# A change to a kernel

A Trainium2 kernel in Tile for eight cores. Each change is traced through the code before it is run; then its result is given, and at the end why.

## The inputs

From the reference program:

~~~python
kernel_name = 'mk_seq_postln_d2_jaxref_r4_5e042b'
~~~

The reference program's inputs, by name, type and shape, before any split over the cores:

~~~text
L0_attn_x: bfloat16 [8, 512, 256]
L0_attn_Wq: bfloat16 [256, 256]
L0_attn_bq: bfloat16 [256]
L0_attn_Wk: bfloat16 [256, 256]
L0_attn_bk: bfloat16 [256]
L0_attn_Wv: bfloat16 [256, 256]
L0_attn_bv: bfloat16 [256]
L0_attn_Wo: bfloat16 [256, 256]
L0_attn_bo: bfloat16 [256]
L0_attn_gamma: bfloat16 [256]
L0_attn_beta: bfloat16 [256]
L0_ffn_weight: bfloat16 [256, 256]
L1_attn_Wq: bfloat16 [256, 256]
L1_attn_Wkv: bfloat16 [128, 256]
L1_attn_Wproj: bfloat16 [256, 256]
L1_ffn_q_w: bfloat16 [1024, 256]
L1_ffn_k_w: bfloat16 [1024, 256]
L1_ffn_v_w: bfloat16 [64, 256, 128]
L1_ffn_o_w: bfloat16 [64, 128, 256]
L1_ffn_sel_v_w: bfloat16 [64, 256]
L1_ffn_sel_o_w: bfloat16 [64, 256]
L1_ffn_route_scale: bfloat16 [1]
~~~

## The kernel

This version passes the check below. Lines that stand in the diff are not repeated here, as marked.

~~~python
import heapq
import math
from contextlib import ExitStack as _Stack
import ml_dtypes
import numpy as np
from concourse import mybir
BF = mybir.dt.bfloat16
F32 = mybir.dt.float32
ALU = mybir.AluOpType
ACT = mybir.ActivationFunctionType
AX = mybir.AxisListType
NT = 4
CORES = ("core_a", "core_b", "hbm")
def input_shard_spec():
    return {"L0_attn_x": (CORES, None, None)}
def _const_tables():
    ident = np.eye(128, dtype=np.float32)
    p = np.arange(128)
    even = ((p // 16) % 2 == 0).astype(np.float32)
    masks = np.stack([even, 1.0 - even], axis=1)
    theta = 1.0 / 10000.0 ** (np.arange(0, 16, 2, dtype=np.float32) / 16)
    fr = np.arange(512, dtype=np.float32)[:, None] * theta[None, :]
    cos = np.concatenate([np.cos(fr), np.cos(fr)], axis=1)
# ... lines 24 to 34 stand in the diff
        tc.sbuf_pool(name="persist", bufs=1) as pp,
        tc.sbuf_pool(name="work", bufs=2) as wp,
        tc.tile_pool(name="dscr", bufs=1, space=_dram()) as dp,
        _Stack() as ltk,
        _Stack() as stk,
        tc.tile_pool(name="psc", bufs=3, space=_psum()) as psc,
        tc.tile_pool(name="pmm", bufs=3, space=_psum()) as pmm,
        tc.tile_pool(name="poa", bufs=2, space=_psum()) as poa,
    ):
        ep = stk.enter_context(tc.tile_pool(name="early", bufs=1))
        def mm():
            return pmm.tile([128, 512], F32, tag="mm", name="mm")
        def mmb():
            return pmm.tile([128, 1024], BF, tag="mm", name="mmb")
# ... lines 49 to 55 stand in the diff
        cs = consts[:, 130:].rearrange("p (n k) -> p n k", n=NT)
        def wload(name, eng, pool=None):
            w = ins[name]
            t = (pool or ep).tile([128, w.shape[0] // 128, w.shape[1]], BF, name=name + "_sb")
# ... lines 60 to 66 stand in the diff
            Y.dma_start(out=bq[:], in_=ins["L0_attn_bq"].rearrange("(k p o) -> p k o", p=128, o=1))
            bk = ep.tile([128, 2, 1], BF, name="bk")
# ... lines 69 to 85 stand in the diff
        Y.dma_start(out=sel_n[64:128, :], in_=ins["L1_ffn_sel_o_w"][:, :])
        qw_n = wload("L1_ffn_q_w", Y)
        kw_n = wload("L1_ffn_k_w", Y)
        vw = pp.tile([128, 64, 2, 128], BF, name="vw")
# ... lines 90 to 96 stand in the diff
        G.memset(ones[:], 1.0)
        ones_b = pp.tile([128, 128], BF, name="ones_b")
        G.memset(ones_b[:], 1.0)
        def tpose(dst_slices, src_slices, evac):
            n = len(src_slices)
            ps = mmb()
            for j, s in enumerate(src_slices):
                T.transpose(ps[:, 128 * j:128 * j + 128], s, ident)
            evac(dst_slices, ps[:, 0:128 * n])
        def vcopy(o, i):
            V.tensor_copy(o, i)
        def scopy(o, i):
            S.copy(o, i)
        rden_all = pp.tile([128, NT, 40], F32, name="rden_all")
        xT = ep.tile([128, 2, 512], BF, name="xT")
        for c in range(2):
            tpose(xT[:, c, :], [x_sb[:, n, 128 * c:128 * c + 128] for n in range(NT)], vcopy)
        xb = ep.tile([128, NT, 256], F32, name="xb")
        q0T = ep.tile([128, 2, 512], BF, name="q0T")
        k0T = ep.tile([128, 2, 2, 512], BF, name="k0T")
        v0 = ep.tile([128, NT, 16, 17], BF, name="v0")
        G.memset(v0[:, :, :, 16:17], 1.0)
        for c in range(2):
            ps = mm()
            for k in range(2):
                T.matmul(ps[:], lhsT=wq0[:, k, 128 * c:128 * c + 128], rhs=xT[:, k, :], start=k == 0, stop=k == 1)
            S.activation(q0T[:, c, :], ps[:], ACT.Identity, bias=bq[:, c, :])
            ps = mm()
            for k in range(2):
# ... lines 126 to 131 stand in the diff
                for k in range(2):
# ... lines 133 to 143 stand in the diff
        selT = ep.tile([128, 2, 128], BF, name="selT")
        qwT = ep.tile([128, 2, 1024], BF, name="qwT")
        kwT = ep.tile([128, 2, 1024], BF, name="kwT")
        tsc = pp.tile([128, 3], F32, name="tsc")
        def g_tern():
# ... lines 149 to 187 stand in the diff
            mv = wp.tile([128, 2], F32, tag="mv", bufs=4, name="mv")
            V.bn_aggr(mv[:], st[:])
            rstd = wp.tile([128, 1], F32, tag="rstd", bufs=4, name="rstd")
            S.activation(rstd[:], mv[:, 1:2], ACT.Ln, bias=eps_t[:])
            S.activation(rstd[:], rstd[:], ACT.Exp, scale=-0.5)
            return mv, rstd
        def ln_apply(dst, src, mv, rstd):
            V.tensor_scalar(out=dst, in0=src, scalar1=mv[:, 0:1], scalar2=rstd[:], op0=ALU.subtract, op1=ALU.mult)
        def ln_apply_act(dst, src, mv, rstd):
            nb = wp.tile([128, 1], F32, tag="nb", bufs=4, name="nb")
            V.tensor_scalar(out=nb[:], in0=mv[:, 0:1], scalar1=rstd[:], scalar2=-1.0, op0=ALU.mult, op1=ALU.mult)
            S.activation(dst, src, ACT.Identity, scale=rstd[:], bias=nb[:])
        def tr_tok(src, tag):
            t = wp.tile([128, 2, 128], BF, tag=tag, name=tag)
            tpose(t[:].rearrange("p c n -> p (c n)"), [src[:, 0:128], src[:, 128:256]], vcopy)
            return t
        k1T = ep.tile([128, NT, 128], BF, name="k1T")
        v1 = ep.tile([128, NT, 4, 17], BF, name="v1")
        G.memset(v1[:, :, :, 16:17], 1.0)
        qpad = [ep.tile([128, 4, 4, 32], BF, name=f"qpad{i}") for i in range(2)]
        kpad = [ep.tile([128, 4, 32], BF, name=f"kpad{i}") for i in range(2)]
        for i in range(2):
            G.memset(qpad[i][:], 0.0)
            G.memset(kpad[i][:], 0.0)
        x3 = pp.tile([128, NT, 256], F32, name="x3")
        x3T = pp.tile([128, 2, 512], BF, name="x3T")
        qfT = pp.tile([128, 8, 512], BF, name="qfT")
        kfT = pp.tile([128, 8, 512], BF, name="kfT")
# ... lines 216 to 222 stand in the diff
            for c in range(2):
                for par in range(2):
                    p0 = ep.tile([128, 4, 4, 128], BF, tag="p0", bufs=5, name="p0")
                    p0s[c, par] = p0
                    for rg in range(4):
                        sc = psc.tile([128, 512], F32, tag="sc", name="sc")
                        for j in range(nk):
                            T.matmul(sc[:, 128 * j:128 * j + 128],
                                     lhsT=k0T[32 * rg:32 * rg + 32, c, par, 128 * j:128 * j + 128],
                                     rhs=q0T[32 * rg:32 * rg + 32, c, 128 * i:128 * i + 128],
# ... lines 233 to 243 stand in the diff
                    for rg in range(4):
                        h = c * 8 + rg * 2 + par
# ... lines 246 to 299 stand in the diff
            S.copy(v1[:, i, :, 0:16], ps[:, 320:384].rearrange("p (h d) -> p h d", d=16))
# ... lines 301 to 312 stand in the diff
            rb = wp.tile([128, 20, 16], BF, tag="rb", name="rb")
# ... lines 314 to 335 stand in the diff
            for g in range(4):
                p1 = ep.tile([128, 2, 4, 128], BF, tag="p1", bufs=6, name="p1")
                p1s.append(p1)
                for jj, j in enumerate(js):
                    sc = psc.tile([128, 512], F32, tag="sc", name="sc")
                    T.matmul(sc[:], lhsT=k1T[32 * g:32 * g + 32, j, :],
                             rhs=qT[32 * g:32 * g + 32, :, :], start=True, stop=True)
                    S.activation(p1[:, jj].rearrange("p r t -> p (r t)"), sc[:], ACT.Exp, scale=0.25)
                    if j == i:
                        pat, base, cm = [[0, 4], [1, 128]], 0, -1
                    else:
# ... lines 347 to 354 stand in the diff
                    h = g * 4 + r
# ... lines 356 to 396 stand in the diff
            S.activation(pe[:].rearrange("p g e -> p (g e)"), ps[:, 0:128], ACT.Exp, scale=-1.0)
            m1 = wp.tile([128, 16], F32, tag="m1", name="m1")
            V.tensor_reduce(out=m1[:], in_=lg[:], axis=AX.X, op=ALU.max)
            eq = wp.tile([128, 16, 8], F32, tag="eq", name="eq")
            V.tensor_tensor(out=eq[:], in0=lg[:], in1=m1[:].unsqueeze(2).to_broadcast([128, 16, 8]), op=ALU.is_ge)
            l2 = wp.tile([128, 16, 8], F32, tag="l2", name="l2")
            V.scalar_tensor_tensor(out=l2[:], in0=eq[:], scalar=-3e38, in1=lg[:], op0=ALU.mult, op1=ALU.add)
# ... lines 404 to 410 stand in the diff
            sm = wp.tile([128, 16], F32, tag="sm", name="sm")
            V.tensor_reduce(out=sm[:], in_=eq[:], axis=AX.X, op=ALU.add)
            V.tensor_scalar(out=sm[:], in0=sm[:], scalar1=1e-9, scalar2=None, op0=ALU.max)
            V.reciprocal(sm[:], sm[:])
# ... lines 415 to 427 stand in the diff
                    for h in range(4):
                        for k in range(2):
# ... lines 430 to 485 stand in the diff
                    for j in range(2):
# ... lines 487 to 541 stand in the diff
def _dram():
    from concourse import bass
    return bass.MemoryType.DRAM
~~~

## The check

Each version is built for the chip and then run in the instruction-level simulator with its race detector on. The run must end, and the outputs must be finite and agree with the reference within bounds. A version can fail by a data race, a semaphore race, a deadlock, NaN or inf, wrong values, a read of memory that it has not written, or a refusal by the build. The simulator fills memory that was never written with NaN and refuses most reads of bytes that still belong to an earlier tile. Tile gives a tile its slot at its first write; tiles of one tag take their slots in the order in which the code first writes them, while other ready work may be reordered; a deadlock over slots is found when the kernel is built.

## Change 1, to the kernel above

~~~diff
--- before.py
+++ after.py
@@ -24,11 +24,43 @@
     sin = np.concatenate([-np.sin(fr), np.sin(fr)], axis=1)
     cs = np.concatenate([cos, sin], axis=1).reshape(NT, 128, 32).transpose(1, 0, 2).reshape(128, NT * 32)
     return np.concatenate([ident, masks, cs], axis=1).astype(ml_dtypes.bfloat16)
+class _Plan:
+    def __init__(self):
+        self.free = {}
+        self.begin(0.0)
+    def begin(self, t):
+        self.cur, self.end, self.last, self.top = t, {}, None, t
+    def op(self, eng, dur):
+        t = self.cur + (0.12 if self.last not in (None, eng) else 0.0)
+        t = max(t, self.free.get(eng, 0.0)) + dur
+        self.free[eng] = self.end[eng] = self.cur = t
+        self.last = eng
+        self.top = max(self.top, t)
+class _Eng:
+    RATE = {"V": 0.85, "S": 0.84, "G": 0.85, "T": 0.52}
+    BASE = {"V": 0.07, "S": 0.08, "G": 0.15, "T": 0.0}
+    def __init__(self, plan, eng, name):
+        self._p, self._e, self._n = plan, eng, name
+    def __getattr__(self, m):
+        f = getattr(self._e, m)
+        def call(*a, **k):
+            o = k.get("out", a[0] if a else None)
+            n = math.prod(o.shape[1:])
+            d = self.BASE[self._n] + n * self.RATE[self._n] / 1000
+            if m == "reciprocal":
+                d *= 8
+            if m == "partition_broadcast":
+                d = 0.9
+            self._p.op(self._n, max(d, 0.03))
+            return f(*a, **k)
+        return call
 def kernel(tc, ins, outs):
     nc = tc.nc
+    plan = _Plan()
     out = outs[0]
     ins = {k: v[tuple(slice(None) for _ in v.shape)] for k, v in ins.items()}
-    V, S, G, T, Y = nc.vector, nc.scalar, nc.gpsimd, nc.tensor, nc.sync
+    V, S, G, T = (_Eng(plan, e, n) for e, n in ((nc.vector, "V"), (nc.scalar, "S"), (nc.gpsimd, "G"), (nc.tensor, "T")))
+    Y, SQ, GQ = nc.sync, nc.scalar, nc.gpsimd
     consts_np = _const_tables()
     consts_d = nc.inline_tensor(consts_np, name="ktab")
     with (
@@ -49,7 +81,7 @@
         x_sb = ep.tile([128, NT, 256], BF, name="x_sb")
         Y.dma_start(out=x_sb[:], in_=ins["L0_attn_x"][0].rearrange("(n p) d -> p n d", p=128))
         consts = pp.tile([128, consts_np.shape[1]], BF, name="consts")
-        S.dma_start(out=consts[:], in_=consts_d[:, :])
+        SQ.dma_start(out=consts[:], in_=consts_d[:, :])
         ident = consts[:, 0:128]
         mask_e = consts[:, 128:129]
         mask_o = consts[:, 129:130]
@@ -60,7 +92,7 @@
             eng.dma_start(out=t[:], in_=w.rearrange("(k p) n -> p k n", p=128))
             return t
         wq0 = wload("L0_attn_Wq", Y)
-        wk0 = wload("L0_attn_Wk", S)
+        wk0 = wload("L0_attn_Wk", SQ)
         wv0 = wload("L0_attn_Wv", Y)
         with nc.allow_non_contiguous_dma(reason="small bias columns"):
             bq = ep.tile([128, 2, 1], BF, name="bq")
@@ -69,17 +101,17 @@
             Y.dma_start(out=bk[:], in_=ins["L0_attn_bk"].rearrange("(k p o) -> p k o", p=128, o=1))
         rows = ep.tile([128, 4, 256], BF, name="rows")
         G.memset(rows[:, 1, :], 0.0)
-        G.dma_start(out=rows[0:1, 1, :], in_=ins["L0_attn_bo"].unsqueeze(0))
+        GQ.dma_start(out=rows[0:1, 1, :], in_=ins["L0_attn_bo"].unsqueeze(0))
         bo_row = rows[:, 1, :]
         for j, nm in ((0, "L0_attn_bv"), (2, "L0_attn_gamma"), (3, "L0_attn_beta")):
-            G.dma_start(out=rows[:, j, :], in_=ins[nm].unsqueeze(0).to_broadcast([128, 256]))
+            GQ.dma_start(out=rows[:, j, :], in_=ins[nm].unsqueeze(0).to_broadcast([128, 256]))
         bv_b, _, gam_b, bet_b = (rows[:, j, :] for j in range(4))
         rs_b = pp.tile([128, 1], BF, name="rs_b")
-        G.dma_start(out=rs_b[:], in_=ins["L1_ffn_route_scale"].unsqueeze(0).to_broadcast([128, 1]))
+        GQ.dma_start(out=rs_b[:], in_=ins["L1_ffn_route_scale"].unsqueeze(0).to_broadcast([128, 1]))
         wo0 = wload("L0_attn_Wo", Y)
-        wt_n = wload("L0_ffn_weight", S)
+        wt_n = wload("L0_ffn_weight", SQ)
         wq1_n = wload("L1_attn_Wq", Y)
-        wkv1_n = wload("L1_attn_Wkv", S)
+        wkv1_n = wload("L1_attn_Wkv", SQ)
         wp1_n = wload("L1_attn_Wproj", Y)
         sel_n = ep.tile([128, 256], BF, name="sel_n")
         Y.dma_start(out=sel_n[0:64, :], in_=ins["L1_ffn_sel_v_w"][:, :])
@@ -90,7 +122,7 @@
         vsrc = ins["L1_ffn_v_w"].rearrange("e (k p) n -> p e k n", p=128)
         for h in range(8):
             Y.dma_start(out=vw[:, 8 * h:8 * h + 8], in_=vsrc[:, 8 * h:8 * h + 8])
-        S.preload_act_table_set("natural_log_exp_and_others")
+        SQ.preload_act_table_set("natural_log_exp_and_others")
         eps_t = pp.tile([128, 1], F32, name="eps_t")
         G.memset(eps_t[:], 1e-5)
         ones = pp.tile([128, 128], F32, name="ones")
@@ -126,6 +158,10 @@
                 T.matmul(ps[:], lhsT=wk0[:, k, 128 * c:128 * c + 128], rhs=xT[:, k, :], start=k == 0, stop=k == 1)
             V.tensor_scalar(out=k0T[:, c, 0, :], in0=ps[:], scalar1=bk[:, c, :], scalar2=mask_e, op0=ALU.add, op1=ALU.mult)
             V.tensor_scalar(out=k0T[:, c, 1, :], in0=ps[:], scalar1=bk[:, c, :], scalar2=mask_o, op0=ALU.add, op1=ALU.mult)
+        flags = set()
+        def need(f):
+            while f not in flags:
+                yield 0.5
         def g_v0():
             for n in range(NT):
                 ps = mm()
@@ -133,11 +169,13 @@
                     T.matmul(ps[:, 0:256], lhsT=xT[:, k, 128 * n:128 * n + 128], rhs=wv0[:, k, :], start=k == 0, stop=k == 1)
                 V.tensor_tensor(out=v0[:, n, :, 0:16], in0=ps[:, 0:256].rearrange("p (h d) -> p h d", h=16),
                                 in1=bv_b.rearrange("p (h d) -> p h d", h=16), op=ALU.add)
-                yield 1.0
+                flags.add(("v0", n))
+                yield 0.2
         def g_xb():
             for n in range(NT):
                 G.tensor_tensor(out=xb[:, n], in0=x_sb[:, n], in1=bet_b, op=ALU.add)
-                yield 3.0
+                flags.add(("xb", n))
+                yield 0.2
         ternT = ep.tile([128, 2, 256], BF, name="ternT")
         wqkv1T = ep.tile([128, 2, 384], BF, name="wqkv1T")
         wp1T = ep.tile([128, 2, 256], BF, name="wp1T")
@@ -149,39 +187,42 @@
             wabs = ep.tile([128, 512], BF, tag="wabs", name="wabs")
             asum = ep.tile([128, 1], F32, name="asum")
             S.activation(wabs[:], wt_n[:].rearrange("p k n -> p (k n)"), ACT.Abs, accum_out=asum[:])
-            yield 1.0
+            yield 0.2
             ps = mm()
             T.matmul(ps[:, 0:1], lhsT=ones[:], rhs=asum[:], start=True, stop=True)
             V.tensor_scalar(out=tsc[:, 0:1], in0=ps[:, 0:1], scalar1=1.0 / 65536.0, scalar2=1e-5, op0=ALU.mult, op1=ALU.max)
             V.tensor_scalar(out=tsc[:, 1:2], in0=tsc[:, 0:1], scalar1=0.5, scalar2=None, op0=ALU.mult)
             V.tensor_scalar(out=tsc[:, 2:3], in0=tsc[:, 0:1], scalar1=-0.5, scalar2=None, op0=ALU.mult)
-            yield 1.0
+            yield 0.2
             tern = ep.tile([128, 2, 256], BF, name="tern")
             tneg = ep.tile([128, 2, 256], BF, tag="tneg", name="tneg")
             V.tensor_scalar(out=tneg[:], in0=wt_n[:], scalar1=tsc[:, 2:3], scalar2=None, op0=ALU.is_lt)
             V.tensor_scalar(out=tern[:], in0=wt_n[:], scalar1=tsc[:, 1:2], scalar2=None, op0=ALU.is_gt)
             V.tensor_tensor(out=tern[:], in0=tern[:], in1=tneg[:], op=ALU.subtract)
-            yield 2.0
+            yield 0.2
             for c in range(2):
                 tpose(ternT[:, c, :], [tern[:, r, 128 * c:128 * c + 128] for r in range(2)], vcopy)
-                yield 1.0
+                yield 0.2
+            flags.add("tern")
         def g_w1():
             for c in range(2):
                 tpose(wqkv1T[:, c, :], [wq1_n[:, 0, 128 * c:128 * c + 128], wq1_n[:, 1, 128 * c:128 * c + 128],
                                         wkv1_n[:, 0, 128 * c:128 * c + 128]], scopy)
-                yield 1.0
+                yield 0.2
             for c in range(2):
                 tpose(wp1T[:, c, :], [wp1_n[:, r, 128 * c:128 * c + 128] for r in range(2)], scopy)
-                yield 1.0
+                yield 0.2
             tpose(selT[:].rearrange("p c n -> p (c n)"), [sel_n[:, 0:128], sel_n[:, 128:256]], scopy)
-            yield 1.0
+            flags.add("w1")
+            yield 0.2
         def g_wqk():
             for dst, src in ((kwT, kw_n), (qwT, qw_n)):
                 for c in range(2):
                     for r0 in (0, 4):
                         tpose(dst[:, c, 128 * r0:128 * r0 + 512],
                               [src[:, r, 128 * c:128 * c + 128] for r in range(r0, r0 + 4)], scopy)
-                        yield 1.0
+                        yield 0.2
+            flags.add("wqk")
         def ln_stats(src):
             st = wp.tile([128, 6], F32, tag="st", bufs=4, name="st")
             V.bn_stats(st[:], src)
@@ -216,7 +257,7 @@
         vf = pp.tile([128, NT, 8, 129], BF, name="vf")
         G.memset(vf[:, :, :, 128:129], 1.0)
         gT = pp.tile([128, 512], BF, name="gT")
-        god = dp.tile([2, 64, 256], BF, name="god")
+        god = dp.tile([NT, 128, 128], BF, name="god")
         def g_main(i):
             nk = i + 1
             p0s = {}
@@ -233,11 +274,12 @@
                                      start=True, stop=True)
                         S.activation(p0[:, rg, 0:nk, :], sc[:, 0:128 * nk].rearrange("p (j t) -> p j t", t=128),
                                      ACT.Exp, scale=0.25)
-                        yield 0.06 + 0.107 * nk
+                        yield "T"
                     G.affine_select(out=p0[:, :, i, :], in_=p0[:, :, i, :],
                                     pattern=[[0, 4], [1, 128]], compare_op=ALU.is_ge, fill=0.0,
                                     base=0, channel_multiplier=-1)
-            yield 0.8
+            yield 0.2
+            yield from need(("v0", i))
             av = mm()
             for c in range(2):
                 for par in range(2):
@@ -246,54 +288,57 @@
                         for j in range(nk):
                             T.matmul(av[:, 17 * h:17 * h + 17], lhsT=p0s[c, par][:, rg, j, :], rhs=v0[:, j, h, :],
                                      start=j == 0, stop=j == nk - 1)
-            yield 0.5 + 0.4 * nk
+            yield 0.2
             avv = av[:, 0:272].rearrange("p (h d) -> p h d", d=17)
             rd = rden_all[:, i, 0:16]
             V.reciprocal(rd.unsqueeze(2), avv[:, :, 16:17])
             o = wp.tile([128, 16, 16], BF, tag="o0", name="o0")
             V.tensor_tensor(out=o[:], in0=avv[:, :, 0:16], in1=rd.unsqueeze(2).to_broadcast([128, 16, 16]), op=ALU.mult)
-            yield 1.0
+            yield 0.2
             oT = tr_tok(o[:].rearrange("p h d -> p (h d)"), "o0T")
-            yield 0.8
+            yield 0.2
             ps = mm()
             for k in range(2):
                 T.matmul(ps[:, 0:256], lhsT=oT[:, k, :], rhs=wo0[:, k, :], start=k == 0, stop=False)
             T.matmul(ps[:, 0:256], lhsT=ones_b[:], rhs=bo_row, start=False, stop=True)
-            yield 0.7
+            yield 0.2
             mv, rstd = ln_stats(ps[:, 0:256])
             y = wp.tile([128, 256], F32, tag="y0", name="y0")
             V.scalar_tensor_tensor(out=y[:], in0=ps[:, 0:256], scalar=mv[:, 0:1], in1=gam_b, op0=ALU.subtract, op1=ALU.mult)
-            yield 1.2
+            yield 0.2
+            yield from need(("xb", i))
             pre = wp.tile([128, 256], F32, tag="pre", name="pre")
             V.scalar_tensor_tensor(out=pre[:], in0=y[:], scalar=rstd[:], in1=xb[:, i, :], op0=ALU.mult, op1=ALU.add)
             mv, rstd = ln_stats(pre[:])
-            yield 1.6
+            yield 0.2
             x1 = wp.tile([128, 256], BF, tag="x1", name="x1")
             ln_apply(x1[:], pre[:], mv, rstd)
             x1r = wp.tile([128, 256], F32, tag="x1r", name="x1r")
             ln_apply_act(x1r[:], pre[:], mv, rstd)
-            yield 0.5
+            yield 0.2
             x1T = tr_tok(x1[:], "x1T")
-            yield 0.8
+            yield from need("tern")
+            yield 0.2
             ps = mm()
             for k in range(2):
                 T.matmul(ps[:, 0:256], lhsT=x1T[:, k, :], rhs=ternT[:, k, :], start=k == 0, stop=k == 1)
-            yield 0.6
+            yield 0.2
             pre = wp.tile([128, 256], F32, tag="pre", name="pre")
             V.scalar_tensor_tensor(out=pre[:], in0=ps[:, 0:256], scalar=tsc[:, 0:1], in1=x1r[:], op0=ALU.mult, op1=ALU.add)
             mv, rstd = ln_stats(pre[:])
-            yield 1.6
+            yield 0.2
             x2 = wp.tile([128, 256], BF, tag="x2", name="x2")
             ln_apply(x2[:], pre[:], mv, rstd)
             x2r = wp.tile([128, 256], F32, tag="x2r", name="x2r")
             ln_apply_act(x2r[:], pre[:], mv, rstd)
-            yield 0.5
+            yield 0.2
             x2T = tr_tok(x2[:], "x2T")
-            yield 0.8
+            yield from need("w1")
+            yield 0.2
             ps = mm()
             for k in range(2):
                 T.matmul(ps[:, 0:384], lhsT=x2T[:, k, :], rhs=wqkv1T[:, k, :], start=k == 0, stop=k == 1)
-            yield 0.6
+            yield 0.2
             qk = ps[:, 0:320].rearrange("p (h d) -> p h d", d=16)
             sq = wp.tile([128, 20, 16], F32, tag="sq", name="sq")
             S.activation(sq[:], qk, ACT.Square)
@@ -301,12 +346,12 @@
             ss = wp.tile([128, 20], F32, tag="ss", name="ss")
             V.tensor_reduce(out=ss[:], in_=sq[:], axis=AX.X, op=ALU.add)
             V.tensor_scalar(out=ss[:], in0=ss[:], scalar1=2.0 ** -60, scalar2=None, op0=ALU.max)
-            yield 1.0
+            yield 0.2
             S.activation(ss[:], ss[:], ACT.Ln)
             S.activation(ss[:], ss[:], ACT.Exp, scale=0.5)
             V.tensor_scalar(out=ss[:], in0=ss[:], scalar1=1e-6, scalar2=None, op0=ALU.add)
             V.reciprocal(ss[:], ss[:])
-            yield 1.1
+            yield 0.2
             qn = wp.tile([128, 20, 16], BF, tag="qn", name="qn")
             V.tensor_tensor(out=qn[:], in0=qk, in1=ss[:].unsqueeze(2).to_broadcast([128, 20, 16]), op=ALU.mult)
             ra = wp.tile([128, 20, 16], BF, tag="ra", name="ra")
@@ -314,22 +359,22 @@
             V.tensor_tensor(out=ra[:], in0=qn[:], in1=cs[:, i, 0:16].unsqueeze(1).to_broadcast([128, 20, 16]), op=ALU.mult)
             V.tensor_tensor(out=rb[:, :, 0:8], in0=qn[:, :, 8:16], in1=cs[:, i, 16:24].unsqueeze(1).to_broadcast([128, 20, 8]), op=ALU.mult)
             V.tensor_tensor(out=rb[:, :, 8:16], in0=qn[:, :, 0:8], in1=cs[:, i, 24:32].unsqueeze(1).to_broadcast([128, 20, 8]), op=ALU.mult)
-            yield 1.2
+            yield 0.2
             qp, kp = qpad[i % 2], kpad[i % 2]
             V.tensor_tensor(out=qp[:, :, :, 0:16].rearrange("p r g d -> p g r d"),
                             in0=ra[:, 0:16, :].rearrange("p (g r) d -> p g r d", g=4),
                             in1=rb[:, 0:16, :].rearrange("p (g r) d -> p g r d", g=4), op=ALU.add)
             V.tensor_tensor(out=kp[:, :, 0:16], in0=ra[:, 16:20, :], in1=rb[:, 16:20, :], op=ALU.add)
-            yield 0.5
+            yield 0.2
             qT = wp.tile([128, 4, 128], BF, tag="q1T", name="q1T")
             pst = mmb()
             for r in range(4):
                 T.transpose(pst[:, 128 * r:128 * r + 128], qp[:, r].rearrange("p g d -> p (g d)"), ident)
             T.transpose(pst[:, 512:640], kp[:].rearrange("p g d -> p (g d)"), ident)
-            yield 0.6
+            yield 0.2
             V.tensor_copy(qT[:].rearrange("p r t -> p (r t)"), pst[:, 0:512])
             S.copy(k1T[:, i, :], pst[:, 512:640])
-            yield 0.6
+            yield 0.2
             js = [i] if i == 0 else [i - 1, i]
             nj = len(js)
             p1s = []
@@ -347,8 +392,8 @@
                         pat, base, cm = [[0, 4], [-1, 128]], -1, 1
                     G.affine_select(out=p1[:, jj], in_=p1[:, jj], pattern=pat, compare_op=ALU.is_ge,
                                     fill=0.0, base=base, channel_multiplier=cm)
-                    yield 0.55
-            yield 1.0
+                    yield "T"
+            yield 0.2
             av = mm()
             for g in range(4):
                 for r in range(4):
@@ -356,41 +401,41 @@
                     for jj, j in enumerate(js):
                         T.matmul(av[:, 17 * h:17 * h + 17], lhsT=p1s[g][:, jj, r, :], rhs=v1[:, j, g, :],
                                  start=jj == 0, stop=jj == nj - 1)
-            yield 1.0
+            yield 0.2
             avv = av[:, 0:272].rearrange("p (h d) -> p h d", d=17)
             rd = rden_all[:, i, 16:32]
             V.reciprocal(rd.unsqueeze(2), avv[:, :, 16:17])
             o = wp.tile([128, 16, 16], BF, tag="o1", name="o1")
             V.tensor_tensor(out=o[:], in0=avv[:, :, 0:16], in1=rd.unsqueeze(2).to_broadcast([128, 16, 16]), op=ALU.mult)
-            yield 0.9
+            yield 0.2
             oT = tr_tok(o[:].rearrange("p h d -> p (h d)"), "o1T")
-            yield 0.8
+            yield 0.2
             ps = mm()
             for k in range(2):
                 T.matmul(ps[:, 0:256], lhsT=oT[:, k, :], rhs=wp1T[:, k, :], start=k == 0, stop=k == 1)
-            yield 0.6
+            yield 0.2
             pre = wp.tile([128, 256], F32, tag="pre", name="pre")
             V.tensor_tensor(out=pre[:], in0=ps[:, 0:256], in1=x2r[:], op=ALU.add)
             mv, rstd = ln_stats(pre[:])
-            yield 1.5
+            yield 0.2
             x3b = wp.tile([128, 256], BF, tag="x3b", name="x3b")
             ln_apply(x3b[:], pre[:], mv, rstd)
             ln_apply_act(x3[:, i, :], pre[:], mv, rstd)
-            yield 0.6
+            yield 0.2
             ts = slice(128 * i, 128 * i + 128)
             tpose(x3T[:, :, ts], [x3b[:, 0:128], x3b[:, 128:256]],
                   lambda o_, i_: V.tensor_copy(o_, i_.rearrange("p (c n) -> p c n", c=2)))
             x3l = wp.tile([128, 256], BF, tag="x3l", name="x3l")
             V.tensor_tensor(out=x3l[:], in0=x3[:, i, :], in1=x3b[:], op=ALU.subtract)
-            yield 0.8
+            yield 0.2
             x3lT = tr_tok(x3l[:], "x3lT")
-            yield 0.8
+            yield 0.2
             ps = mm()
             for k in range(2):
                 T.matmul(ps[:, 0:128], lhsT=x3T[:, k, ts], rhs=selT[:, k, :], start=k == 0, stop=False)
             for k in range(2):
                 T.matmul(ps[:, 0:128], lhsT=x3lT[:, k, :], rhs=selT[:, k, :], start=False, stop=k == 1)
-            yield 0.6
+            yield 0.2
             lg = wp.tile([128, 16, 8], F32, tag="lg", name="lg")
             V.tensor_copy(lg[:].rearrange("p g e -> p (g e)"), ps[:, 0:128])
             pe = wp.tile([128, 16, 8], F32, tag="pe", name="pe")
@@ -404,7 +449,7 @@
             m2 = wp.tile([128, 16], F32, tag="m2", name="m2")
             V.tensor_reduce(out=m2[:], in_=l2[:], axis=AX.X, op=ALU.max)
             V.tensor_tensor(out=eq[:], in0=lg[:], in1=m2[:].unsqueeze(2).to_broadcast([128, 16, 8]), op=ALU.is_ge)
-            yield 1.6
+            yield 0.2
             V.tensor_scalar(out=pe[:], in0=pe[:], scalar1=1.0, scalar2=None, op0=ALU.add)
             V.reciprocal(pe[:], pe[:])
             V.tensor_tensor(out=eq[:], in0=eq[:], in1=pe[:], op=ALU.mult)
@@ -415,13 +460,17 @@
             V.tensor_scalar(out=sm[:], in0=sm[:], scalar1=rs_b[:], scalar2=None, op0=ALU.mult)
             gt = wp.tile([128, 16, 8], BF, tag="gt", name="gt")
             V.tensor_tensor(out=gt[:], in0=eq[:], in1=sm[:].unsqueeze(2).to_broadcast([128, 16, 8]), op=ALU.mult)
-            yield 2.4
+            yield 0.2
             pst = mmb()
             T.transpose(pst[:, 0:128], gt[:].rearrange("p g e -> p (g e)"), ident)
             V.tensor_copy(gT[:, ts], pst[:, 0:128])
-            Y.dma_start(out=god[i // 2, :, 128 * (i % 2):128 * (i % 2) + 128], in_=gT[64:128, ts])
-            yield 0.8
-            heapq.heappush(chains, (clock[0] + 2.5, next(seq), g_v(i)))
+            Y.dma_start(out=god[i], in_=gT[:, ts])
+            yield 0.2
+            vq.append((plan.cur + 2.5, i))
+            if not vbusy:
+                vbusy.append(1)
+                push(plan.cur + 2.5, 1.5, g_v())
+            yield from need("wqk")
             for wT, dst in ((kwT, kfT), (qwT, qfT)):
                 for h0 in (0, 4):
                     ps = mm()
@@ -430,56 +479,90 @@
                             T.matmul(ps[:, 128 * h:128 * h + 128], lhsT=wT[:, k, 128 * (h0 + h):128 * (h0 + h) + 128],
                                      rhs=x3T[:, k, ts], start=k == 0, stop=k == 1)
                     S.copy(dst[:, h0:h0 + 4, ts], ps[:].rearrange("p (h t) -> p h t", h=4))
-                    yield 1.0
-        vfree = [0.0]
-        def g_v(i):
-            ts = slice(128 * i, 128 * i + 128)
-            for hh in range(2):
-                ps = poa.tile([128, 512], F32, tag="acc", name="vacc")
-                for h4 in range(4):
-                    while vfree[0] > clock[0]:
-                        yield vfree[0] - clock[0] + 0.01
-                    vfree[0] = clock[0] + 1.2
-                    h = hh * 4 + h4
-                    if h % 2 == 0:
-                        row = wp.tile([1, 16, 128], BF, tag="row", bufs=2, name="row")
-                        Y.dma_start(out=row[:], in_=gT[8 * h:8 * h + 16, ts])
-                    gb = wp.tile([128, 8, 128], BF, tag="gb", bufs=2, name="gb")
-                    G.partition_broadcast(gb[:].rearrange("p e t -> p (e t)"),
-                                          row[0:1, 8 * (h % 2):8 * (h % 2) + 8, :].rearrange("p e t -> p (e t)"))
-                    xg = wp.tile([128, 2, 8, 128], BF, tag="xg", bufs=2, name="xg")
-                    V.tensor_tensor(out=xg[:], in0=x3T[:, :, ts].unsqueeze(2).to_broadcast([128, 2, 8, 128]),
-                                    in1=gb[:].unsqueeze(1).to_broadcast([128, 2, 8, 128]), op=ALU.mult)
-                    for e in range(8):
+                    yield 0.2
+        vq, vbusy, vdone, parked = [], [], [], []
+        def g_v():
+            while vq:
+                t, i = vq.pop(0)
+                if t > plan.cur:
+                    yield t - plan.cur
+                ts = slice(128 * i, 128 * i + 128)
+                for hh in range(2):
+                    ps = poa.tile([128, 512], F32, tag="acc", name="vacc")
+                    for h4 in range(4):
+                        h = hh * 4 + h4
+                        if h % 2 == 0:
+                            gb = wp.tile([128, 2, 8, 128], BF, tag="gb", bufs=2, name="gb")
+                            Y.dma_start(out=gb[:].rearrange("p h e t -> p (h e t)"),
+                                        in_=god[i, 8 * h:8 * h + 16, :].rearrange("e t -> (e t)").unsqueeze(0).to_broadcast([128, 2048]))
+                        xg = wp.tile([128, 2, 8, 128], BF, tag="xg", bufs=2, name="xg")
                         for k in range(2):
-                            T.matmul(ps[:, 128 * h4:128 * h4 + 128], lhsT=xg[:, k, e, :], rhs=vw[:, 8 * h + e, k, :],
-                                     start=e == 0 and k == 0, stop=e == 7 and k == 1)
-                    yield 0.0
-                S.copy(vf[:, i, hh * 4:hh * 4 + 4, 0:128], ps[:].rearrange("p (h d) -> p h d", h=4))
-        chains, clock = [], [0.0]
+                            V.tensor_tensor(out=xg[:, k], in0=x3T[:, k, ts].unsqueeze(1).to_broadcast([128, 8, 128]),
+                                            in1=gb[:, h % 2], op=ALU.mult)
+                            yield "V"
+                        for e in range(8):
+                            for k in range(2):
+                                T.matmul(ps[:, 128 * h4:128 * h4 + 128], lhsT=xg[:, k, e, :], rhs=vw[:, 8 * h + e, k, :],
+                                         start=e == 0 and k == 0, stop=e == 7 and k == 1)
+                        yield "V"
+                    S.copy(vf[:, i, hh * 4:hh * 4 + 4, 0:128], ps[:].rearrange("p (h d) -> p h d", h=4))
+                vdone.append(i)
+                yield "V"
+            vbusy.clear()
+            if len(vdone) == NT:
+                for off, g in parked:
+                    push(plan.top, off, g)
+        heap = []
         seq = iter(range(10**9))
-        for t, g in ((5.0, g_v0()), (8.0, g_main(0)), (9.5, g_xb()), (10.5, g_main(1)), (11.5, g_tern()), (15.0, g_main(2)),
-                     (18.0, g_w1()), (23.0, g_main(3)), (25.0, g_wqk())):
-            heapq.heappush(chains, (t, next(seq), g))
-        while chains:
-            clock[0], _, g = heapq.heappop(chains)
-            try:
-                dt = next(g)
-            except StopIteration:
-                continue
-            heapq.heappush(chains, (clock[0] + dt, next(seq), g))
-        stk.close()
-        lp = ltk.enter_context(tc.tile_pool(name="late", bufs=1, reuse_waits="tile"))
-        ow = lp.tile([128, 64, 256], BF, name="ow")
-        osrc = ins["L1_ffn_o_w"].rearrange("e p d -> p e d")
-        for h in range(8):
-            Y.dma_start(out=ow[:, 8 * h:8 * h + 8], in_=osrc[:, 8 * h:8 * h + 8])
-        wctx = {}
-        def stage_att(qh, heads=range(8)):
-            qs = slice(256 * qh, 256 * qh + 256)
-            for h in heads:
-                gb = lp.tile([128, 8, 256], BF, tag="gbo", bufs=2, name="gbo")
-                Y.dma_start(out=gb[:], in_=god[qh, 8 * h:8 * h + 8, :].unsqueeze(0).to_broadcast([128, 8, 256]))
+        early = [0]
+        def push(t, off, g):
+            heapq.heappush(heap, (t + off, next(seq), t, off, g))
+        def run():
+            while heap:
+                _, _, t, off, g = heapq.heappop(heap)
+                plan.begin(t)
+                try:
+                    r = next(g)
+                except StopIteration:
+                    continue
+                if r == "park":
+                    if len(vdone) < NT:
+                        parked.append((off, g))
+                    else:
+                        push(plan.cur, off, g)
+                elif isinstance(r, str):
+                    push(plan.end.get(r, plan.cur), off, g)
+                else:
+                    push(plan.top + r, off, g)
+        late = {}
+        def early_chain(g):
+            early[0] += 1
+            yield from g
+            early[0] -= 1
+            if early[0]:
+                return
+            stk.close()
+            lp = ltk.enter_context(tc.tile_pool(name="late", bufs=1, reuse_waits="tile"))
+            late["lp"] = lp
+            ow = lp.tile([128, 64, 256], BF, name="ow")
+            late["ow"] = ow
+            osrc = ins["L1_ffn_o_w"].rearrange("e p d -> p e d")
+            for h in range(8):
+                Y.dma_start(out=ow[:, 8 * h:8 * h + 8], in_=osrc[:, 8 * h:8 * h + 8])
+            push(plan.cur, 0.0, g_att())
+            push(plan.cur + 1.0, 0.0, g_att())
+        heads = [(qh, h) for qh in range(2) for h in range(8)]
+        mine = pp.tile([128, NT, 256], BF, name="mine")
+        oacc, wctx = {}, {}
+        oq, obusy = [], []
+        def g_att():
+            lp = late["lp"]
+            while heads:
+                qh, h = heads.pop(0)
+                qs = slice(256 * qh, 256 * qh + 256)
+                gb = lp.tile([128, 2, 8, 128], BF, tag="gbo", bufs=2, name="gbo")
+                Y.dma_start(out=gb[:].rearrange("p n e t -> p n (e t)"),
+                            in_=god[2 * qh:2 * qh + 2, 64 + 8 * h:72 + 8 * h, :].rearrange("n e t -> n (e t)").unsqueeze(0).to_broadcast([128, 2, 1024]))
                 pf = lp.tile([128, NT, 256], BF, tag="pf", bufs=2, name="pf")
                 for j2 in range(2):
                     sc = psc.tile([128, 2, 256], F32, tag="sc", name="sc")
@@ -487,55 +570,72 @@
                         T.matmul(sc[:, j, :], lhsT=kfT[:, h, 128 * (2 * j2 + j):128 * (2 * j2 + j) + 128],
                                  rhs=qfT[:, h, qs], start=True, stop=True)
                     S.activation(pf[:, 2 * j2:2 * j2 + 2, :], sc[:], ACT.Exp, scale=1.0 / math.sqrt(128.0))
+                    yield "T" if j2 == 0 else 0.1
+                yield "park"
                 av = mm()
                 for q in range(2):
                     for j in range(NT):
                         T.matmul(av[:, 129 * q:129 * q + 129], lhsT=pf[:, j, 128 * q:128 * q + 128], rhs=vf[:, j, h, :],
                                  start=j == 0, stop=j == NT - 1)
+                yield 0.1
                 avv = av[:, 0:258].rearrange("p (q d) -> p q d", q=2)
                 rd = rden_all[:, 2 * qh:2 * qh + 2, 32 + h:33 + h]
                 V.reciprocal(rd, avv[:, :, 128:129])
                 ctx = wp.tile([128, 2, 128], BF, tag="ctx", name="ctx")
                 V.tensor_tensor(out=ctx[:], in0=avv[:, :, 0:128], in1=rd.to_broadcast([128, 2, 128]), op=ALU.mult)
+                yield 0.1
                 pst = mmb()
                 for q in range(2):
                     T.transpose(pst[:, 128 * q:128 * q + 128], ctx[:, q, :], ident)
+                yield 0.1
                 ctxT = wp.tile([128, 256], BF, tag="ctxT", name="ctxT")
                 S.copy(ctxT[:], pst[:, 0:256])
+                yield 0.1
                 for q in range(2):
-                    wc = lp.tile([128, 8, 128], BF, tag="wc", bufs=18, name="wc")
+                    wc = lp.tile([128, 8, 128], BF, tag="wc", bufs=14, name="wc")
                     cq = slice(128 * q, 128 * q + 128)
-                    V.tensor_tensor(out=wc[:], in0=ctxT[:, cq].unsqueeze(1).to_broadcast([128, 8, 128]), in1=gb[:, :, cq], op=ALU.mult)
+                    V.tensor_tensor(out=wc[:], in0=ctxT[:, cq].unsqueeze(1).to_broadcast([128, 8, 128]), in1=gb[:, q], op=ALU.mult)
                     wctx[2 * qh + q, h] = wc
-        mine = pp.tile([128, NT, 256], BF, name="mine")
-        oacc = {}
-        def stage_o(i, heads=range(8)):
-            if i not in oacc:
-                oacc[i] = poa.tile([128, 512], F32, tag="acc", name="oacc")
-            ps = oacc[i][:, 0:256]
-            for h in heads:
+                    lag = 0 if q == 0 or qh == 0 else 3
+                    if h >= lag:
+                        oq.append((2 * qh + q, h - lag))
+                    if h == 7:
+                        oq.extend((2 * qh + q, hh) for hh in range(8 - lag, 8))
+                if not obusy:
+                    obusy.append(1)
+                    push(plan.cur + 0.1, 0.3, g_o())
+                yield 0.1
+        def g_o():
+            ow = late["ow"]
+            while oq:
+                i, h = oq.pop(0)
+                if i not in oacc:
+                    oacc[i] = poa.tile([128, 512], F32, tag="acc", name="oacc")
+                ps = oacc[i][:, 0:256]
                 for e in range(8):
                     T.matmul(ps, lhsT=wctx[i, h][:, e, :], rhs=ow[:, 8 * h + e, :],
                              start=h == 0 and e == 0, stop=h == 7 and e == 7)
-            if 7 not in heads:
-                return
+                if h == 7:
+                    push(plan.cur + 0.1, -1.0, g_out(i))
+                yield 0.0
+            obusy.clear()
+        def g_out(i):
             pre = wp.tile([128, 256], F32, tag="pre", name="pre")
-            V.tensor_tensor(out=pre[:], in0=ps, in1=x3[:, i, :], op=ALU.add)
+            V.tensor_tensor(out=pre[:], in0=oacc[i][:, 0:256], in1=x3[:, i, :], op=ALU.add)
             mv, rstd = ln_stats(pre[:])
             ln_apply(mine[:, i, :], pre[:], mv, rstd)
-            ev = lp.tile([128, 8, 256], BF, tag="ev", bufs=1, name="ev")
+            yield 0.1
+            ev = late["lp"].tile([128, 8, 256], BF, tag="ev", bufs=2, name="ev")
             with tc.collective(replica_groups=[list(range(8))], shared_outs=[ev[:]], sems=1) as cc:
                 (recv,) = cc.sems
                 cc.remote_dma_broadcast_einops(ev[:], mine[:, i, :], remote_sem=recv, repeat="R p f -> S p R f")
                 cc.wait_inc(recv, 16, acquire=[ev[:]])
             Y.dma_start(out=out[:, 128 * i:128 * i + 128, :].rearrange("r p d -> p r d"), in_=ev[:])
-        stage_att(0)
-        for i in range(2):
-            for c in range(4):
-                stage_att(1, [4 * i + c])
-                stage_o(i, [2 * c, 2 * c + 1])
-        stage_o(2)
-        stage_o(3)
+        plan.free.clear()
+        for t, off, g in ((5.0, 0.0, g_v0()), (7.0, 0.0, g_main(0)), (8.5, 4.0, g_xb()), (8.0, 1.0, g_main(1)), (9.0, 1.0, g_tern()),
+                          (9.0, 2.0, g_main(2)), (12.0, 1.5, g_w1()), (10.0, 3.0, g_main(3)), (20.0, 1.5, g_wqk())):
+            push(t, off, early_chain(g))
+        run()
 def _psum():
     from concourse import bass
     return bass.MemoryType.PSUM
~~~

### Trace

1. Hunks, in order.
 - `_Plan` and `_Eng`: a build-time timing model wrapped round V, S, G, T. DMAs and the table preload move to `Y`, `SQ`, `GQ`.
 - `flags`/`need`: gates on `("v0", n)`, `("xb", n)`, "tern", "w1", "wqk". Fixed yields become 0.2 or "T".
 - `god`: [2,64,256] to [NT,128,128], written whole by `god[i] <- gT[:, ts]`.
 - `g_v`: one chain over `vq`; `row` and `partition_broadcast` go; `gb` becomes [128,2,8,128], loaded from `god`.
 - Start times of `g_main`: 8, 10.5, 15, 23 become 7, 8, 9, 10 with offsets 0, 1, 2, 3.
 - Late phase: `g_att` twice, `g_o`, `g_out`; `wc` 18 to 14 slots, `ev` 1 to 2, `gbo` reshaped, `mine` earlier.

2. Wrapper. `call` takes `k.get("out", a[0])` and `o.shape[1:]`; each printed call gives its output as `out=` or first. Every printed DMA goes through an unwrapped name. Arguments pass unchanged, so no operand alters.

3. `god` indices. `god[i, 8*h:8*h+16, :]` for h = 0, 2, 4, 6 reads rows 0..63; flattened it is 2048 elements, the size of `gb` per partition. Attention reads rows 64+8h..71+8h, the last being 120..127, giving [128,2,1024]. `i` enters `vq` only after the `god[i]` DMA is traced. `g_att` starts after all early chains end. Writer precedes reader in every case.

4. Space. `wp`: `row` frees 2 x 4 KiB, `gb` grows from 4 to 8 KiB, net minus 4 KiB. `late`: `wc` minus 8 KiB, `ev` plus 4 KiB. Both shrink.

5. Is `stk.close()` premature? `early[0] += 1` runs on a chain's first step, not when pushed. `g_v0` starts at 5.0 and takes about 0.87 per trip, so it ends near 8.5; `g_main(0)` starts at key 7.0, making the count 2. `g_main(0)` cannot finish before `need("wqk")`, and `g_wqk` starts at key 21.5, after all others. Zero comes only at the true end. `g_v` uses no `ep` tile.

6. Late order. The two `g_att` chains run the same operations, A first, on modelled engines that serve first come first. Both park long before the last `g_v`, which needs sixteen V steps of about 0.94 per pass, and are released A then B. So `oq` receives h ascending, and `start=h == 0` comes first. `vdone` is appended after the `vf` copy, so the park protects `vf`.

7. Does `g_main(i)` read `k1T[:, i-1]` before it is written? No flag guards it. Offsets 0..3 and growing score work keep chain i behind chain i-1 at that step. Nothing printed inverts it, though the margin rests on the model.

8. The main chains now overlap far more. Which tiles with two slots live long? `wp` has `bufs=2`. `x2r` has no `bufs` of its own: written by `ln_apply_act(x2r[:], pre[:], mv, rstd)`, last read by `in0=ps[:, 0:256], in1=x2r[:]`, after the whole second attention. `pre` also has two slots, and `pre` of the x2 stage is freed only after that `x2r` write has read it.

9. Slots if chains 2 and 3 are traced through x2 before chain 0 reaches its final `pre`.
 - `x2r`: chains 0 and 1 hold both slots.
 - Chain 2 takes `pre`; its `x2r` waits for chain 0's final add.
 - Chain 3 takes the other `pre`; its `x2r` waits as well.
 - Chain 0's final `pre` comes later in the order of that tag and needs a slot; both are held by chains 2 and 3.
 - That add is the only release of chain 0's `x2r`. The wait is closed.
 Reordering ready work cannot help: neither tag has a free slot, and a tag's first writes keep code order.

10. Does the plan trace them in that order? Scores yield "T", so the chains step at TensorE speed while the S clock piles up: 16 x 0.19, 0.30, 0.40, 0.51, about 22 in all from 7, so S is booked to about 30. Chain 0 reaches its first `ln_stats` near 14.3 and finds S booked to about 24; its second finds about 30. It enters x2 near 34.

11. From there to its final `pre`, chain 0 needs x2 1.1, x2T 0.75, matmul 0.8, squares 1.1, Ln/Exp and reciprocal 1.3, rotation 1.3, pads 0.6, transposes 0.5, copies 1.0, scores and masks 2.9, av 0.7, divide 1.2, oT 0.75, projection 0.5: about 14.5, hence 48.5.

12. Chain 3 ends its scores near 31, av and normalising bring it to about 36, the first `pre` near 37, the second near 40.5; with offset 3 its key is about 43.5. Chain 2 is several units earlier. Both come before 48.5. VectorE contention stretches all chains; a step's place is its end time plus a constant offset, so chain 0 gains only a few units. The gap of about 5 might shrink, but nothing in the code forces chain 0 to finish first.

13. Did the old times avoid this? Chain 3 started at 23, with 16 x 0.488 of score time, so its x2 came at least 15 after chain 0's, about when chain 0's own release was traced. The fixed stagger limited how many `pre` slots could be blocked, and no `need` replaces it.

14. Other tags. `mm` has three slots, but no chain takes a second `mm` while its first still has reads to come, so the chains pass through. `x1r` lives only four steps and is freed by the next `pre`. `wc` with 14 slots is drained by `g_o` at about 1.06 per entry, with at most three delayed entries of row 3.

15. Finding. Indices, space and late ordering hold. The bunched main chains probably close a cycle between the two slots of `pre` and the two of `x2r`, which the build would report as a deadlock. The estimate depends on hand-computed plan times, so a pass remains possible; an inversion on `k1T` ranks behind it.

Verdict before the run: it deadlocks (chance of passing: 36 in 100).

### Result

The version passed the check.

## Why change 1 passed

A near version read memory that it had not written, or went out of bounds:

~~~text
concourse.bass_interp.WorkerFailure: Worker process crashed during simulation: 1 (exit code 1), 2 (exit code 1), 3 (exit code 1), 4 (exit code 1), 5 (exit code 1), 6 (exit code 1), 7 (exit code 1), 8 (exit code 1)
Worker 1 raised RuntimeError: Attempt to read data for sbuf tensor qwT_210 (id: 37) accessed memory that's uninitialized
(The other workers' errors are in this exception's `raised`, and on stderr.)
~~~

From that version to this one (the hunks that bear on the fault; 8 others are left out):

~~~diff
--- before.py
+++ after.py
@@ -159,4 +159,8 @@
             V.tensor_scalar(out=k0T[:, c, 0, :], in0=ps[:], scalar1=bk[:, c, :], scalar2=mask_e, op0=ALU.add, op1=ALU.mult)
             V.tensor_scalar(out=k0T[:, c, 1, :], in0=ps[:], scalar1=bk[:, c, :], scalar2=mask_o, op0=ALU.add, op1=ALU.mult)
+        flags = set()
+        def need(f):
+            while f not in flags:
+                yield 0.5
         def g_v0():
             for n in range(NT):
@@ -215,4 +223,5 @@
                               [src[:, r, 128 * c:128 * c + 128] for r in range(r0, r0 + 4)], scopy)
                         yield 0.2
+            flags.add("wqk")
         def ln_stats(src):
             st = wp.tile([128, 6], F32, tag="st", bufs=4, name="st")
@@ -620,5 +634,5 @@
         plan.free.clear()
         for t, off, g in ((5.0, 0.0, g_v0()), (7.0, 0.0, g_main(0)), (8.5, 4.0, g_xb()), (8.0, 1.0, g_main(1)), (9.0, 1.0, g_tern()),
-                          (9.0, 2.0, g_main(2)), (12.0, 4.0, g_w1()), (10.0, 3.0, g_main(3)), (25.0, 4.0, g_wqk())):
+                          (9.0, 2.0, g_main(2)), (12.0, 1.5, g_w1()), (10.0, 3.0, g_main(3)), (20.0, 1.5, g_wqk())):
             push(t, off, early_chain(g))
         run()
~~~

The easiest place to break is a read traced before its writer. Chains are interleaved by modelled time alone, so a `g_main` step can be traced ahead of the side chain that fills its operand. The near version has no flags, and there a read of `qwT` reached bytes that nothing had written yet: "sbuf tensor qwT_210 ... accessed memory that's uninitialized". Only `g_wqk` fills `qwT`, through `tpose(dst[:, c, 128 * r0:128 * r0 + 512], ...`, and its reader is the loop `for wT, dst in ((kwT, kfT), (qwT, qfT))`.

Here `yield from need("wqk")` stands directly before that loop, and `flags.add("wqk")` comes after the last `tpose`. The gate yields 0.5 until the flag exists, so every write of both tables is traced before the first read, whatever the modelled clock says. Tile then orders the pair by its tracked dependencies. The gates for `("v0", i)`, `("xb", i)`, "tern" and "w1" close the same hole for `v0`, `xb`, `ternT`, `wqkv1T`, `wp1T` and `selT`.

`g_w1` and `g_wqk` also start earlier, but the flags, not the times, carry correctness. The slots of `pre` and `x2r` closed no cycle, since the build gave a program that ran to its end.

On a chip. No chip run of this version is shown, and a pass in the simulator leaves that open.

The trace in hindsight. Steps 10 to 12 went wrong. Step 10 lets the score chains step at TensorE speed, but after each of a chain's first three groups of four scores `G.affine_select` runs in the same step as the next `T.matmul`, so in the model that matmul waits about 0.7 for it and carries the shared T clock along. Step 9 is a sound conditional: its cycle closes only if chains 2 and 3 both take `pre` and queue for `x2r` before chain 0's last `pre` is written. Step 12 got that order from a hand sum with a gap of about 5, conceded that the gap "might shrink", and step 15 still called the cycle probable. The run shows that no such cycle closed; which chain reached its final `pre` first is not shown. Replaying `_Plan.op` and the heap keys, whose constants are printed, would have settled it beforehand.

Beyond the list in step 1, the real risk got one sentence, in step 5, about `need("wqk")`, used there only to date `stk.close()`. No step went through the five flags and asked whether each is set after the last write and awaited before the first read.

Step 7's suspicion about `k1T` did no harm in this run; the trace left its ordering to the model.

To carry over. When a build-time clock decides the order in which interleaved generators emit code, check for each flag that it is set after the last write of what it covers and awaited before the first read of that. A forecast of a slot cycle that depends on emission order needs the heap replayed, not estimated.
